# A change to a kernel

A Trainium2 kernel in raw Bass. Each change is traced through the code before it is run; then its result is given, and at the end why.

## The inputs

From the reference program:

~~~python
kernel_name = 'mk_rec_standalone_d1_rec_r8_705aee'
_drawn_inputs = setup_inputs
def setup_inputs(seed: int=0):
    np.random.seed(seed)
    _w = jnp.asarray
    def _rec_inputs():
        import jax
        import jax.numpy as jnp
        _rk = jax.random.key(seed)
        r_input = jax.random.randint(jax.random.fold_in(_rk, 1), (512, 200), 23, 149997, jnp.int32)
        return r_input
    r_input = _rec_inputs()
    def _L0_rec_setup():
        import jax, jax.numpy as jnp
        import numpy as np
        NTOKEN = 18750
        NINP = 64
        NHID = 2 * NINP
        NEDGE = 300000
        B, L = (64, 200)
        def gcn_conv(x, W, b, src, dst, n):
            h = x @ W
            deg = jnp.zeros((n,), h.dtype).at[dst].add(1.0) + 1.0
            dinv = jax.lax.rsqrt(deg)
            norm = dinv[src] * dinv[dst]
            agg = jax.ops.segment_sum(h[src] * norm[:, None], dst, num_segments=n)
            return agg + h * (dinv * dinv)[:, None] + b
        key = jax.random.key(seed)
        ks = jax.random.split(key, 8)
        def xavier(k, shape):
            scale = (2.0 / (shape[0] + shape[1])) ** 0.5
            return scale * jax.random.normal(k, shape, jnp.float32)
        emb = xavier(ks[0], (NTOKEN, NINP)).at[0].set(0.0)
        W1 = xavier(ks[1], (NINP, NHID))
        b1 = jnp.zeros((NHID,), jnp.float32)
        W2 = xavier(ks[2], (NHID, NINP))
        b2 = jnp.zeros((NINP,), jnp.float32)
        edge_index = jax.random.randint(ks[3], (2, NEDGE), 0, NTOKEN, dtype=jnp.int32).astype(jnp.int64)
        inp = jax.random.randint(ks[4], (B, L), 0, NTOKEN, dtype=jnp.int32).astype(jnp.int64)
        input_timestamp = jax.random.randint(ks[5], (B, L), 0, 37500, dtype=jnp.int32).astype(jnp.int64)
        return {'emb': emb, 'W1': W1, 'b1': b1, 'W2': W2, 'b2': b2, 'input': inp, 'input_timestamp': input_timestamp, 'edge_index': edge_index}
    _L0_rec_all = _L0_rec_setup()
    _L0_rec_in = {k: v for k, v in _L0_rec_all.items() if k in ('emb', 'W1', 'b1', 'W2', 'b2', 'input_timestamp', 'edge_index')}
    del _L0_rec_all
    return {'r_input': r_input, 'L0_rec_emb': _L0_rec_in['emb'], 'L0_rec_W1': _L0_rec_in['W1'], 'L0_rec_b1': _L0_rec_in['b1'], 'L0_rec_W2': _L0_rec_in['W2'], 'L0_rec_b2': _L0_rec_in['b2'], 'L0_rec_input_timestamp': _L0_rec_in['input_timestamp'], 'L0_rec_edge_index': _L0_rec_in['edge_index']}
def setup_inputs(seed=0):
    import zlib
    import numpy as np
    out = dict(_drawn_inputs(seed))
    spreads = {'L0_rec_b1': (0.0, 0.1), 'L0_rec_b2': (0.0, 0.1)}
    factors = {'L0_rec_emb': 8.0, 'L0_rec_W1': 8.0}
    for name, (base, spread) in spreads.items():
        noise = np.random.default_rng([zlib.crc32(name.encode()), seed]).standard_normal(out[name].shape)
        drawn = base * np.exp(spread * noise) if base else spread * noise
        out[name] = jnp.asarray(drawn.astype(out[name].dtype))
    for name, factor in factors.items():
        out[name] = (out[name] * factor).astype(out[name].dtype)
    return out
~~~

## The kernel

This version passes the check below. Parts that the changes do not touch are left out, as marked.

~~~python
import struct
from contextlib import ExitStack
import concourse.bass as bass
from concourse import mybir
ALU = mybir.AluOpType
ACT = mybir.ActivationFunctionType
AX = mybir.AxisListType
F32 = mybir.dt.float32
BF16 = mybir.dt.bfloat16
I32 = mybir.dt.int32
I16 = mybir.dt.int16
P = 128
NODES, F, HID, EDGES = 18750, 64, 128, 300000
# ... lines 14 to 23 left out
BLOCKS = -(-NODES // P)
BB = 8
NBATCH = 19
PADB = BB * NBATCH
FULLB = NODES // P
TAIL = NODES - FULLB * P
PARTS = 3
ROW = PARTS * F
ARENA = 260 * ROW
CHUNKS, SB = 5, 16
COLS = (1 << SB) // P
ALL = CHUNKS * COLS
FOUR = 4 * COLS
ROWS = ALL // P
EC = 2352
EFULL = EDGES // P
EREST = EDGES - EFULL * P
ECOLS = EFULL + 2
NOWHERE = 19000
NOSRC = 32767
# ... lines 44 to 53 stand in the diff
ROOM, QROW = 32, 64
SEEN = 3 * QROW
UNIT, OU = 4, 64
PER_Q = (QROW - ROOM) // UNIT
PER_CELL = WIN * PER_Q
HALF_U = OU // 2
OT = 2 * SPE
BT = 8
HB = BT // 2
NB = -(-ST // BT)
# ... lines 64 to 69 left out
DEEP = 3
# ... lines 71 to 81 left out
NROWS = BLOCKS * P
# ... lines 83 to 96 left out
def gcn_program(nc, r_input, emb, w1, b1, w2, b2, edges, out):
# ... lines 98 to 100 left out
    over = nc.dram_tensor("over", (GT * P, PER_CELL), F32, kind="Internal").ap()
    table1 = nc.dram_tensor("table1", (BLOCKS * P, ROW), BF16, kind="Internal").ap()
# ... lines 103 to 105 left out
    with ctx:
        def sb(name, shape, dt):
            return ctx.enter_context(nc.sbuf_tensor(name, shape, dt))
        def sem(name):
            return ctx.enter_context(nc.semaphore(name))
        arena = sb("arena", [P, ARENA], BF16)
        xtab = arena[:, 0:PADB * ROW]
        xtab4 = xtab.rearrange("p (b a f) -> p b a f", a=PARTS, f=F)
        acc = arena[:, PADB * ROW:PADB * ROW + 2 * PADB * F].bitcast(F32)
        acc3 = acc.rearrange("p (b f) -> p b f", f=F)
# ... lines 116 to 152 left out
        iorep = sb("iorep", [P, BLOCKS, TT], BF16)
        oh = sb("oh", [P, max(BLOCK_BUFS * BLOCKS * HH, DEEP * BT * SUP * P)], BF16)
        grow_t = sb("grow_t", [P, max(STEP_BUFS * P * HH, DEEP * BT * ROW)], BF16)
        steps_oh = grow_t[:, 0:STEP_BUFS * P * HH].rearrange("p (s e) -> p s e", s=STEP_BUFS)
        block_oh = oh[:, 0:BLOCK_BUFS * BLOCKS * HH].rearrange("p (s e) -> p s e", s=BLOCK_BUFS)
# ... lines 158 to 164 left out
        res = sb("res", [P, 2, BB * F], F32)
        zt = res
# ... lines 167 to 194 left out
        dinv = sb("dinv", [P, PADB], F32)
        deg = sb("deg", [P, PADB], F32)
        nwt = sb("nwt", [P, PADB], F32)
        diff = sb("diff", [P, P], F32)
        stepsum = sb("stepsum", [P, PADB], F32)
        colf = sb("colf", [P, P], F32)
        rowf = sb("rowf", [P, 1], F32)
        ident = sb("ident", [P, P], F32)
        ident_h = sb("ident_h", [P, P], BF16)
        ones = sb("ones", [P, P], BF16)
        onesf = sb("onesf", [P, P], F32)
        minus_h = onesf[:, 0:P // 2].bitcast(BF16)
        zero = sb("zero", [P, BLOCKS], BF16)
# ... lines 208 to 214 left out
        w12 = sb("w12", [P, P], F32)
# ... lines 216 to 227 left out
        lrow = sb("lrow", [P, F], F32)
        fill = res[:, :, :].rearrange("p n f -> p (n f)")[:, 0:FILL * F]
        xblk = stepsum[:, :]
        xsrc = sb("xsrc", [P, 1], I32)
        xdsf = sb("xdsf", [P, 1], F32)
        xoh = diff[:, 0:P // 2].bitcast(BF16)
        xends = sb("xends", [1, 2], F32)
        xends_i = sb("xends_i", [1, 2], I32)
# ... lines 236 to 241 stand in the diff
        w_in = sem("w_in")
        req_in = sem("req_in")
        iotas = sem("iotas")
        const = sem("const")
        hist_oh = sem("hist_oh")
        hist_mm = sem("hist_mm")
        hist_steps = sem("hist_steps")
        hist_lanes = sem("hist_lanes")
        nlo_ready = sem("nlo_ready")
        counted = sem("counted")
        step = sem("step")
        deg_steps = sem("deg_steps")
        deg_ready = sem("deg_ready")
        root = sem("root")
        scaled = sem("scaled")
        hi_done = sem("hi_done")
        mid_done = sem("mid_done")
        lo_done = sem("lo_done")
# ... lines 260 to 309 left out
        x_oh = sem("x_oh")
        x_mm = sem("x_mm")
        x_chain = sem("x_chain")
        held = sem("held")
        setup_mm = sem("setup_mm")
        w_turned = sem("w_turned")
        w_made = sem("w_made")
        node_tr = sem("node_tr")
# ... lines 318 to 323 stand in the diff
        unit_hi = sem("unit_hi")
        unit_res = sem("unit_res")
        unit_mid = sem("unit_mid")
        unit_lo = sem("unit_lo")
        tab1_out = [sem(f"tab1_out{n}") for n in range(UR)]
        tab_in = [sem(f"tab_in{n}") for n in range(4)]
        x_sums = sem("x_sums")
        x_out = sem("x_out")
# ... lines 332 to 344 left out
        PIECES = [(0, 37), (37, 74), (74, 110), (110, BLOCKS)]
        steps = []
        turns = []
        done, cur, other = 0, k_b, k_a
        CUT = 3 * COLS
        def cut_last():
            what, stride, src, dst, before, wide, cut = steps[-1]
            assert what == "exchange" and stride < COLS
            steps[-1] = (what, stride, src, dst, before, wide, CUT)
            return done + (0 if cut else 2)
        for k in range(1, SB + 1):
# ... lines 356 to 358 left out
            for bit in range(k - 1, -1, -1):
# ... lines 360 to 364 left out
                if fresh:
                    done = cut_last()
                    turns.append((done, cur, CHUNKS))
# ... lines 368 to 372 left out
        for k in range(SB + 1, SB + 4):
            done = cut_last()
            turns.append((done, cur, CHUNKS if k == SB + 1 else 4))
# ... lines 376 to 391 left out
            turns.append((done, cur, wide // COLS))
# ... lines 393 to 400 left out
        TURNED = [sum(t[2] for t in turns[:n]) for n in range(len(turns) + 1)]
        HALVES_AT, upto = [], AT_ONCE
        for i, what in enumerate(steps):
            n = PER_TURN if what[0] in ("from_l", "from_t", "units") else PER_STEP[i % len(PER_STEP)]
            HALVES_AT.append(range(min(upto, HALVES), min(upto + n, HALVES)))
            upto += n
        TURN_STEP = [i for i, what in enumerate(steps) if what[0] in ("from_l", "from_t", "units")]
        BUILT = [HALVES_AT[i].start for i in TURN_STEP]
        LAST_TURN = BUILT.index(HALVES)
# ... lines 410 to 439 left out
        LATE = [sl for sl in range(SPE) if close_batch(sl) - 2 < LISTED]
# ... lines 441 to 460 left out
        PLAN, MINI = zip(*(planned(layer) for layer in range(2)))
        ITEMS = [[item for now in plan for item in now] for plan in PLAN]
# ... lines 463 to 538 left out
        def bank_plan(layer):
            last = {bank: (0, 0, ("half", -1)) for bank in (0, 1, 4, 5, 6, 7)}
# ... lines 541 to 543 left out
            def take(j, who, until):
                nonlocal count
                bank = min((b for b in last if last[b][1] <= j), key=lambda b: last[b][0])
# ... lines 547 to 559 left out
        HALF_BANK, GUEST_BANK = zip(*(bank_plan(layer) for layer in range(2)))
        GUEST_BANK[0][("turn", 0)] = (7, None)
        def b3(x):
            return x.rearrange("p (b f) -> p b f", f=F)
# ... lines 564 to 572 left out
        def _(sp):
# ... lines 574 to 582 left out
            sp.dma_start(b2r[:, :], b2.rearrange("(a f) -> a f", a=1).to_broadcast([P, F])).then_inc(w_in, 16)
# ... lines 584 to 588 left out
            sp.dma_start(acc3[:, 0:FULLB, :], emb[0:FULLB * P, :].rearrange("(b p) f -> p b f", p=P)).then_inc(emb_in, 16)
            sp.dma_start(acc3[0:TAIL, FULLB, :], emb[FULLB * P:NODES, :]).then_inc(emb_in, 16)
            for g in range(NBATCH):
                sp.wait_ge(lo_done, g + 1)
                sp.dma_start(table[g * BB * P:(g + 1) * BB * P, :].rearrange("(b p) f -> p b f", p=P),
                             xtab[:, g * BB * ROW:(g + 1) * BB * ROW].rearrange("p (b f) -> p b f", f=ROW)).then_inc(tab_out, 16)
# ... lines 595 to 615 left out
            def unit_out(layer, u, b, n):
# ... lines 617 to 620 left out
                else:
                    sp.wait_ge(unit_x, NU + u + 1)
                    sp.wait_ge(tab1_out[u % UR], rows_out(u, u % UR))
                    for b1, n1, row in stores(b, n):
                        sp.dma_start(nodes[row:row + n1 * P, :].rearrange("(b p) f -> p b f", p=P),
                                     acc3[:, b1:b1 + n1, :]).then_inc(tab1_out[u % UR], 16)
            rows = out.rearrange("a b f -> (a b) f").rearrange("(p r t) f -> p r (t f)", p=P, t=FILL)
            def fill_part(i):
                if i == 0:
                    sp.wait_ge(tab1_out[LAST_UNIT % UR], rows_out(LAST_UNIT + 1, LAST_UNIT % UR))
                    sp.dma_start(lrow[:, :], nodes[LAST_AT:LAST_AT + 1, :].to_broadcast([P, F])).then_inc(last_in, 16)
# ... lines 632 to 634 left out
            def sources_in(layer, p):
# ... lines 636 to 639 left out
                sp.dma_start(srow[:, p % SBUFS, 0:n * P],
                             srel[p * BT:p * BT + n, :].rearrange("t e -> (t e)").rearrange("(a x) -> a x", a=1)
                             .to_broadcast([P, n * P])).then_inc(srow_in[p % SBUFS], 16)
# ... lines 643 to 673 left out
        def _(pool):
# ... lines 675 to 747 left out
            for layer in range(2):
                rows_of = (table, table1)[layer]
                if layer == 0:
                    pool.wait_ge(tab_out, 16 * NBATCH)
# ... lines 752 to 755 left out
                for half, what, n, q in ISSUED[layer]:
# ... lines 757 to 770 left out
                    else:
# ... lines 772 to 774 left out
                        kind, blk, part = ITEMS[layer][n]
# ... lines 776 to 791 left out
                with pool.If(many >= 1):
# ... lines 793 to 808 left out
                    else:
                        for b, n, rows in NODE_ROWS:
                            pool.dma_start(nodes[rows:rows + n * P, :].rearrange("(b p) f -> p b f", p=P),
                                           acc3[:, b:b + n, :]).then_inc(x_out, 16)
                        pool.wait_ge(x_out, X_ROWS)
                        pool.dma_start(fill.rearrange("p (t f) -> p t f", f=F),
                                       nodes[LAST_AT:LAST_AT + 1, :].unsqueeze(1).to_broadcast([P, FILL, F])).then_inc(x_out, 16)
                        pool.wait_ge(x_out, X_ROWS + 16)
                        pool.dma_start(result.rearrange("(p r t) f -> p r (t f)", p=P, t=FILL),
                                       fill.unsqueeze(1).to_broadcast([P, RT // FILL, FILL * F])).then_inc(x_out, 16)
                        pool.wait_ge(x_out, X_ROWS + 32)
                        pool.sem_inc(round_done, 1)
                        with pool.Fori(0, RCOLS // ROUND) as r:
                            pool.wait_ge(out_idx, r + 1)
                            pool.sem_inc(held, 1)
                            for t in range(ROUND):
                                pool.indirect_dma_start(
                                    out=acc[:, t * F:(t + 1) * F], out_offset=None, in_=nodes,
                                    in_offset=bass.IndirectOffsetOnAxis(ap=oidx[:, 0, t:t + 1], axis=0)).then_inc(gathered[t // OG], 16)
                            for q in range(QG):
                                pool.wait_ge(gathered[q], (r + 1) * (16 * OG) + 16 * ring_used(2, q))
                                pool.sem_inc(held, 1)
                                for t in range(q * OG, (q + 1) * OG):
                                    pool.indirect_dma_start(
                                        out=result, out_offset=bass.IndirectOffsetOnAxis(ap=oidx[:, 1, t:t + 1], axis=0),
                                        in_=acc[:, t * F:(t + 1) * F], in_offset=None,
# ... lines 835 to 842 left out
        def _(act):
            act.wait_ge(setup_mm, 1)
            act.wait_ge(w_in, 64)
            act.activation(w1t[:, 0:F], psum[6][:, 0:F], ACT.Copy).then_inc(w_turned, 1)
            act.activation(w1t[:, F:2 * F], psum[6][:, 0:F], ACT.Copy).then_inc(w_turned, 1)
            act.activation(b1r[:, :], b1r[:, :], ACT.Copy, scale=b1s[:, 0:1]).then_inc(w_turned, 1)
            act.wait_ge(setup_mm, 3)
            act.activation(w12[0:F, 0:F], psum[5][0:F, 0:F], ACT.Copy).then_inc(w_made, 1)
            act.activation(w12[F:2 * F, F:2 * F], psum[5][F:2 * F, 0:F], ACT.Copy).then_inc(w_made, 1)
            act.activation(c12[:, :], psum[4][:, 0:F], ACT.Copy).then_inc(w_made, 1)
            act.wait_ge(nlo_ready, 1)
            act.activation(first_sign[:, :], nlo[:, 0:1], ACT.Sign)
            def lanes(lo, up):
                for s, n in enumerate(LANES_BY_ACT):
                    if lo <= n < up:
                        if s >= STEP_BUFS:
                            act.wait_ge(hist_mm, LANES_BY_ACT[s - STEP_BUFS] + 1)
                        for t in range(HH):
# ... lines 861 to 885 stand in the diff
            for what, k, src, dst, before, wide, cut in steps:
                if what in ("from_l", "from_t", "units"):
                    lanes(lanes_before(n_turn - 1) if n_turn else 0, lanes_before(n_turn))
                    if what != "from_l":
                        for c in range(turns[n_turn][2]):
                            to = dst[:, c * COLS:(c + 1) * COLS]
                            if k == SB + 1 and c == 4:
                                to = k_e[:, :]
                            if what == "units" and k == SB + 3 and c:
                                to = turns[n_turn][1][:, c * COLS:(c + 1) * COLS]
# ... lines 896 to 902 stand in the diff
                    weigh_after(n_turn)
                    n_turn += 1
            for n in (1, 3):
                act.wait_ge(lead_mm, n + 1)
                act.activation(v_row[:, n * COLS:(n + 1) * COLS], psum[n][:, :], ACT.Copy).then_inc(lead_act, 1)
            def rank(g, half):
                span = slice(half * TILES // 2, (half + 1) * TILES // 2)
                n = (g - 1) * 2 + half
# ... lines 911 to 919 left out
            for layer in range(2):
                for j in range(NB + LAG):
                    if j < NB:
                        act.wait_ge(ymm, layer * NB + j + 1 - DEEP + FREE)
                        for h in range(HB):
                            act.wait_ge(gmm, HB * layer * NB + HB * j + h + 1)
                            act.activation(grow[:, (layer * NB + j) % DEEP, h * 2 * ROW:(h + 1) * 2 * ROW],
                                           psum[HALF_BANK[layer][HB * j + h][0]][:, 0:2 * ROW],
                                           ACT.Copy).then_inc(evac, 1)
                    if layer and j == FILL_FROM - 3:
                        act.wait_ge(last_in, 16)
                        act.activation(fill.rearrange("p (t f) -> p t f", f=F), lrow[:, :].unsqueeze(1).to_broadcast([P, FILL, F]),
                                       ACT.Copy).then_inc(fill_ready, 1)
                    if layer == 0 and 1 <= j < RANKED:
                        rank(EARLY + (j - 1) // 2, (j - 1) % 2)
                    if layer == 0:
                        for u, b, n in units_at(0, j - 3):
# ... lines 937 to 939 left out
                            act.activation(xpart[:, u % UR, 0:n, 0, :], acc3[:, b:b + n, :], ACT.Copy).then_inc(unit_hi, 1)
                        for u, b, n in units_at(0, j - 5):
                            act.wait_ge(unit_res, u + 1)
                            act.activation(xpart[:, u % UR, 0:n, 1, :], b3(xres[:, u % UR, 0:n * F]), ACT.Copy).then_inc(unit_mid, 1)
        @block.tensor
        def _(pe):
# ... lines 946 to 950 left out
            pe.transpose(psum[6][:, 0:F], w1s[:, :], ident[0:F, 0:F]).then_inc(setup_mm, 1)
            pe.wait_ge(w_turned, 3)
            pe.matmul(psum[5][:, 0:F], w1t[:, :], w2s[:, :], start=True, stop=True).then_inc(setup_mm, 1)
            pe.matmul(psum[4][:, 0:F], b1r[:, :], w2s[:, :], start=True, stop=True).then_inc(setup_mm, 1)
            def count_half(n):
                blk = block_oh[:, n % BLOCK_BUFS, :].rearrange("p (s j t) -> p s j t", s=HH // TT, t=TT)
                pe.wait_ge(hist_oh, n + 1)
                if n in LANES_BY_DVE:
                    s = LANES_BY_DVE.index(n)
                    lane = lane_oh[:, s % LANE_BUFS, :].rearrange("p (s j t) -> p s j t", s=HH // TT, t=TT)
                    pe.wait_ge(hist_lanes, s + 1)
                else:
                    s = LANES_BY_ACT.index(n)
# ... lines 964 to 1014 stand in the diff
                if EV[n][1]:
                    pe.wait_ge(ev_act, EV[n][1])
                for c in range(units):
                    if c * COLS == CUT:
                        pe.wait_ge(k_stage, ready)
                    for q in range(COLS // P):
# ... lines 1021 to 1030 stand in the diff
            for c in range(CHUNKS):
                for q in range(4):
                    for h in range(2):
                        mm = pe.matmul(psum[c][:, q * P:(q + 1) * P], lead_h[:, h, 4 * c + q:4 * c + q + 1].to_broadcast([P, P]),
                                       ident_h[:, :], start=(h == 0), stop=(h == 1))
                mm.then_inc(lead_mm, 1)
            def turn_cells(g):
                pe.wait_ge(rel_ready, g + 1)
                bank, before = GUEST_BANK[0][("turn", g)]
                if g:
                    bank_free(*before)
                pe.transpose(psum[bank][:, 0:P], turn_row[:, g % 2, :], ident[:, :]).then_inc(cell_tr, 1)
# ... lines 1043 to 1055 left out
            for layer in range(2):
                tab_seen = [0]
                def table_to(blk):
                    while layer and tab_seen[0] < len(PIECES) and blk >= (PIECES[tab_seen[0] - 1][1] if tab_seen[0] else 0):
# ... lines 1060 to 1062 left out
                for i, item in enumerate(ITEMS[layer]):
                    out_of[item] = i % OHRING
                place = {item: i for i, item in enumerate(ITEMS[layer])}
                def gather(j, t):
                    c = j * BT + t
                    w = c % CELLS
                    table_to(min(w * WIN + WIN, BLOCKS) - 1)
                    bank = psum[HALF_BANK[layer][HB * j + t // 2][0]]
                    for q in range(WIN):
                        mm = pe.matmul(bank[q * ROOM:(q + 1) * ROOM, t % 2 * ROW:(t % 2 + 1) * ROW],
                                       s_oh[:, j % SBUFS, t * P + q * ROOM:t * P + (q + 1) * ROOM],
                                       xtab[:, (w * WIN + q) * ROW:(w * WIN + q + 1) * ROW], start=True, stop=True)
                    if t % 2:
                        mm.then_inc(gmm, 1)
                def sums(sl, k):
                    return py[sl % 2][:, k * ROW:(k + 1) * ROW]
                def own_rows(sl):
                    b = first_block(sl)
                    table_to(min(b + SUP, BLOCKS) - 1)
# ... lines 1082 to 1086 left out
                def surplus(j):
                    mini = []
                    for item in PLAN[layer][j]:
                        kind, blk, n = item
                        if kind == "o":
                            u = rows_in(item)
                            for k in range(SUP):
                                mm = pe.matmul(sums(blk, k), ooh[:, out_of[item], k * P:(k + 1) * P], zring[:, u, :],
                                               start=False, stop=False)
                            mm.then_inc(zmm, 1)
                        else:
                            mini.append(item)
                    if mini:
                        pe.wait_ge(flag_ready, 1)
                        bank, before = GUEST_BANK[layer][("mini", LATE.index(MINI[layer][j]))]
                        bank_free(*before)
                        pt = psum[bank]
                        ring = [rows_in(item) for item in mini]
                        for k in range(SUP):
                            for n, u in enumerate(ring):
                                mm = pe.matmul(pt[:, k * ROW:(k + 1) * ROW], ooh[:, out_of[mini[n]], k * P:(k + 1) * P], zring[:, u, :],
                                               start=(n == 0), stop=(n == 1))
                                if k == SUP - 1:
                                    mm.then_inc(zmm, 1)
                def scatter(j, t):
# ... lines 1112 to 1117 left out
                    for k in range(SUP):
                        mm = pe.matmul(sums(sl, k), dwin[:, (layer * NB + j) % DEEP, t, k * P:(k + 1) * P],
                                       grow[:, (layer * NB + j) % DEEP, t * ROW:(t + 1) * ROW],
                                       start=False, stop=(w == CELLS - 1 and k == SUP - 1))
                    if t == BT - 1 or c == ST - 1:
                        mm.then_inc(ymm, 1)
# ... lines 1124 to 1132 left out
                for j in range(NB):
                    pe.wait_ge(d_ready, layer * NB + j + 1)
                    if layer == 0:
# ... lines 1136 to 1138 left out
                        if j == OVER_AT:
                            pe.wait_ge(o_ready, 1)
                            pe.wait_ge(targets_ready, GT)
                            bank, before = GUEST_BANK[0][("over", 0)]
                            bank_free(*before)
                            for h in range(2):
                                mm = pe.transpose(psum[bank][:, h * SPE:(h + 1) * SPE], o_keys[0:SPE, h * P:(h + 1) * P], ident[0:SPE, 0:SPE])
                            mm.then_inc(o_tr, 1)
                        if j == FLAG_AT:
                            pe.wait_ge(bad_ready, 1)
                            pe.wait_ge(o_sources, 1)
                            bank, before = GUEST_BANK[0][("flag", 0)]
                            bank_free(*before)
                            pe.matmul(psum[bank][:, 0:1], ones[:, :], bad_h[:, :], start=True, stop=True).then_inc(bad_mm, 1)
# ... lines 1153 to 1163 left out
                with pe.If(many >= 1):
                    pe.wait_ge(x_keys, 16 * (layer + 1))
                    for c in range(CHUNKS):
                        for q in range(4):
                            mm = pe.transpose(psum[c][:, q * P:(q + 1) * P], k_a[:, c * COLS + q * P:c * COLS + (q + 1) * P], ident[:, :])
                        mm.then_inc(x_turn, 1)
                    with pe.Fori(0, ALL) as t:
                        pe.wait_ge(x_idx, t + (layer * ALL + 1))
                        pe.transpose(psum[7][0:1, 0:P], xdsf[:, 0:1], ident[:, :]).then_inc(x_tr, 1)
# ... lines 1173 to 1177 left out
                        with pe.Fori(0, s + 1) as j:
                            visits.add()
                            pe.wait_ge(x_oh, visits.value())
                            for a in range(PARTS):
                                mm = pe.matmul(psum[6][:, 0:F], xoh, zring[:, 0, a * F:(a + 1) * F],
                                               start=(a == 0), stop=(a == PARTS - 1))
                            mm.then_inc(x_mm, 1)
# ... lines 1185 to 1187 left out
        def _(dve):
# ... lines 1189 to 1192 left out
            def note(ins):
                at[0] += 1
                ins.then_inc(step, 1)
            def link(ins):
                at[0] += 1
                ins.then_inc(step, 1)
                dve.wait_ge(step, at[0])
            def compared(to, d, m, n):
                return dve.tensor_tensor(to.rearrange("p (s j t) -> p s j t", s=HH // TT, t=TT),
                                         iorep[:, 0:m, :].unsqueeze(1).to_broadcast([P, HH // TT, m, TT]),
                                         d[:, n * HH:(n + 1) * HH].rearrange("p (s t) -> p s t", t=TT).unsqueeze(2)
                                         .to_broadcast([P, HH // TT, m, TT]), ALU.is_equal)
            def one_hots(n):
                if n >= BLOCK_BUFS:
                    dve.wait_ge(hist_mm, n - BLOCK_BUFS + 1)
                compared(block_oh[:, n % BLOCK_BUFS, :], dhi, BLOCKS, n).then_inc(hist_oh, 1)
                if n in LANES_BY_DVE:
                    s = LANES_BY_DVE.index(n)
                    if s >= LANE_BUFS:
                        dve.wait_ge(hist_mm, LANES_BY_DVE[s - LANE_BUFS] + 1)
# ... lines 1213 to 1215 left out
            dve.memset(acc[:, FULLB * F:], 0.0)
# ... lines 1217 to 1220 left out
            dve.memset(zero[:, :], 0.0)
            dve.memset(w12[:, :], 0.0)
            dve.memset(ones[:, :], 1.0)
            dve.memset(onesf[:, :], 1.0)
            dve.memset(deg[:, :], 1.0)
# ... lines 1226 to 1231 left out
            link(dve.tensor_scalar(ident[:, :], colf[:, :], rowf[:, 0:1], None, ALU.is_equal))
            link(dve.tensor_copy(ident_h[:, :], ident[:, :]))
            dve.tensor_tensor(diff[:, 1:P], ident[:, 1:P], ident[:, 0:P - 1], ALU.subtract)
            link(dve.tensor_tensor(diff[:, 0:1], ident[:, 0:1], ident[:, P - 1:P], ALU.add))
# ... lines 1236 to 1243 left out
            note(dve.tensor_scalar(minus[:, :], bound[:, :], -1.0, 0.5, ALU.mult, ALU.add))
# ... lines 1245 to 1247 left out
            note(dve.tensor_scalar(lowest[:, :], lowest[:, :], 16, None, ALU.logical_shift_left))
# ... lines 1249 to 1260 left out
            for n in range(AT_ONCE // 2):
# ... lines 1262 to 1265 left out
            made = k_b[:, 0:ECOLS]
# ... lines 1267 to 1271 left out
            link(dve.scalar_tensor_tensor(out=made.bitcast(I32), in0=srce, scalar=9, in1=key_b,
                                          op0=ALU.logical_shift_left, op1=ALU.bitwise_or))
            link(dve.tensor_copy(k_b[:, ECOLS:ALL], k_b[:, ECOLS - 1:ECOLS].to_broadcast([P, ALL - ECOLS])))
            dve.wait_ge(iotas, 4 + SB - 6)
            link(dve.tensor_scalar(sgn_t[:, 6, :], sgn_t[:, 6, :], odd[:, 0:1], None, ALU.add))
            for sgn in (sgn_t[:, 6:7, :], sgn_l):
                link(dve.tensor_scalar(sgn[:, :, :], sgn[:, :, :], 1.0, -2.0, ALU.is_equal, ALU.mult))
                link(dve.tensor_scalar(sgn[:, :, :], sgn[:, :, :], 1.0, None, ALU.add))
            for n in range(AT_ONCE // 2, AT_ONCE):
# ... lines 1281 to 1294 stand in the diff
                if i == 4:
                    dve.wait_ge(root, 1)
                    link(dve.reciprocal(dinv[:, :], nwt[:, :]))
                    link(dve.tensor_tensor(nwt[:, :], dinv[:, :], dinv[:, :], ALU.mult))
                    link(dve.tensor_tensor(nwt[:, :], nwt[:, :], deg[:, :], ALU.mult))
                    link(dve.tensor_scalar(nwt[:, :], nwt[:, :], -0.5, 1.5, ALU.mult, ALU.add))
                    link(dve.tensor_tensor(dinv[:, :], dinv[:, :], nwt[:, :], ALU.mult))
                    note(dve.memset(dinv[:, BLOCKS:PADB], 0.0))
                    link(dve.tensor_scalar(dinv[:, FULLB:BLOCKS], rowf[:, :], float(TAIL), dinv[:, FULLB:BLOCKS], ALU.is_lt, ALU.mult))
                    dve.sem_inc(scaled, 1)
            def requests(n):
# ... lines 1306 to 1316 left out
                elif n == 2:
                    link(dve.tensor_scalar(t1.bitcast(F32), req[:, :], float(LAST), None, ALU.is_lt))
                    note(dve.tensor_scalar(pbase[:, :], rowf[:, :], float(RT), None, ALU.mult))
# ... lines 1320 to 1324 left out
                elif n == RND1:
# ... lines 1326 to 1331 left out
                    note(dve.tensor_scalar(bad[:, BAD_REQ:BAD_REQ + 1], top8[:, 0:1], 0.0, None, ALU.is_gt))
# ... lines 1333 to 1336 left out
            n_turn, came = 0, None
            for i, (what, k, src, dst, before, wide, cut) in enumerate(steps):
# ... lines 1339 to 1343 left out
                if what == "sign":
                    a, b = (x.rearrange("p (g j) -> p g j", j=P) for x in (src, dst))
                    dve.tensor_tensor(b, a, sgn_t[:, k:k + 1, :].to_broadcast([P, ALL // P, P]), ALU.mult).then_inc(k_stage, 1)
# ... lines 1347 to 1362 left out
                else:
                    requests(n_turn)
                    n_turn += 1
                    def came(c0, c1, n=n_turn - 1, k=k, dst=dst, rows=what == "from_l"):
                        if rows:
                            for c in range(c0, c1):
                                dve.wait_ge(turned, TURNED[n] + c + 1)
                                to, sgn = dst[:, c * COLS:(c + 1) * COLS], sgn_l[:, k - 8, :]
                                if k == SB and c in (1, 3):
                                    dve.scalar_tensor_tensor(out=to, in0=psum[c][:, 0:COLS], scalar=-1.0, in1=sgn,
                                                             op0=ALU.mult, op1=ALU.mult).then_inc(ev_dve, 1)
                                else:
                                    dve.tensor_tensor(to, psum[c][:, 0:COLS], sgn, ALU.mult).then_inc(ev_dve, 1)
# ... lines 1376 to 1378 left out
                    if not cut:
                        dve.wait_ge(ev_act, EV[n_turn][1])
# ... lines 1381 to 1389 left out
            dve.wait_ge(lo_done, NBATCH)
# ... lines 1391 to 1513 left out
            def prepare(j):
# ... lines 1515 to 1532 left out
                if j == OVER_AT + 2:
# ... lines 1534 to 1536 left out
                    to, low8, none = sidx[:, :], k_e[:, 0:OT].bitcast(I32), k_e[:, OT:2 * OT]
# ... lines 1538 to 1550 left out
            for layer in range(2):
# ... lines 1552 to 1561 left out
                def late_out(sl):
                    pt = psum[GUEST_BANK[0][("mini", LATE.index(sl))][0]]
                    b = first_block(sl)
                    dve.wait_ge(zmm, RING + max(i for i, item in enumerate(ITEMS[0]) if item[:2] == ("m", sl)) + 1)
# ... lines 1566 to 1576 left out
                def units_step(j):
                    for u, b, n in units_at(layer, j - 1):
# ... lines 1579 to 1584 left out
                        for blk in range(b, b + n):
                            made = dve.scalar_tensor_tensor(out=acc3[:, blk, :], in0=acc3[:, blk, :], scalar=dinv[:, blk:blk + 1],
                                                            in1=add[:, :], op0=ALU.mult, op1=ALU.add)
                        made.then_inc(unit_x if layer else unit_sum, 1)
                    if layer:
                        return
                    for u, b, n in units_at(layer, j - 2):
                        dve.wait_ge(unit_sum, u + 1)
                        dve.tensor_tensor(acc3[:, b:b + n, :], acc3[:, b:b + n, :],
                                          dinv[:, b:b + n].unsqueeze(2).to_broadcast([P, n, F]), ALU.mult).then_inc(unit_x, 1)
# ... lines 1595 to 1609 left out
                def item_one_hot(item):
                    kind, blk, n = item
# ... lines 1612 to 1616 left out
                for j in range(NB):
# ... lines 1618 to 1621 left out
                    for c in range(j * BT, min((j + 1) * BT, ST)):
                        made = dve.tensor_scalar(dwin[:, (layer * NB + j) % DEEP, c % BT, :], io_h[:, :], dl[:, c:c + 1], None, ALU.is_equal)
                    made.then_inc(d_ready, 1)
# ... lines 1625 to 1635 left out
                with dve.If(many >= 1):
# ... lines 1637 to 1658 left out
                    for c in range(CHUNKS):
# ... lines 1660 to 1662 left out
                        to = k_b[:, c * COLS:(c + 1) * COLS]
# ... lines 1664 to 1674 left out
                    with dve.Fori(0, ALL) as t:
# ... lines 1676 to 1687 left out
                        first = dve.value_load(xends_i[0:1, 0:1], min_val=0, max_val=PADB - 1)
# ... lines 1689 to 1750 left out
~~~

## The check

Each version is built for the chip and then run in the instruction-level simulator with its race detector on. The run must end, and the outputs must be finite and agree with the reference within bounds. A version can fail by a data race, a semaphore race, a deadlock, NaN or inf, wrong values, a read of memory that it has not written, or a refusal by the build. The simulator fills memory that was never written with NaN and refuses most reads of bytes that still belong to an earlier tile. The race detector takes semaphore waits and drains, with what follows from them, as order. Queue order serves between TensorE's matmuls and transposes, except in the row-tile case below; on another engine it does not order a compute instruction's write after an earlier compute instruction's read, whatever the distance. It also counts as data races, when nothing orders them, two engines on one PSUM bank and 32-partition quadrant, reads included; two matmuls from different row tiles of one tiling mode into one bank and quadrant; and two Pool instructions in which different Q7 cores both read or both write the same 16 partitions, the cores being counted from each operand's start partition. A wait on an engine's compute instruction covers its earlier compute instructions. Most reads of SBUF or PSUM bytes last written under another tensor's name are refused, padding included.

## Change 1, to the kernel above

~~~diff
--- before.py
+++ after.py
@@ -44,10 +44,10 @@
 HH = 8
 TT = 2
 HALVES = EC // HH
-LANES_BY_DVE = [n for n in range(HALVES) if n % 6 == 5]
-LANES_BY_ACT = [n for n in range(HALVES) if n % 6 != 5]
+LANES_BY_DVE = [n for n in range(HALVES) if n % 5 == 4]
+LANES_BY_ACT = [n for n in range(HALVES) if n % 5 != 4]
 BLOCK_BUFS, LANE_BUFS, STEP_BUFS = 5, 2, 4
-AT_ONCE, PER_STEP, PER_TURN = 8, (2, 2, 2, 1), 2
+AT_ONCE, PER_STEP, PER_TURN = 8, (2,), 1
 SUP, SPE, WIN = 2, 74, 4
 CELLS = 37
 ST = SPE * CELLS
@@ -236,6 +236,7 @@
         xspan = sb("xspan", [1, 1], I32)
         psum = [ctx.enter_context(nc.psum_tensor(f"ps{i}", [P, 512], F32)) for i in range(8)]
         py = psum[2:4]
+        by_steps, by_lanes = psum[7][:, 0:BLOCKS], psum[7][:, 256:256 + BLOCKS]
         emb_in = sem("emb_in")
         dst_in = sem("dst_in")
         src_in = sem("src_in")
@@ -318,6 +319,7 @@
         node_zt = sem("node_zt")
         node_mm = sem("node_mm")
         node_x = sem("node_x")
+        node_h = sem("node_h")
         rest_mm = sem("rest_mm")
         unit_sum = sem("unit_sum")
         unit_x = sem("unit_x")
@@ -861,25 +863,35 @@
                             last_step = act.activation(steps_oh[:, s % STEP_BUFS, t * P:(t + 1) * P], colf[:, :], ACT.Sign,
                                                        bias=nlo[:, n * HH + t:n * HH + t + 1])
                         last_step.then_inc(hist_steps, 1)
+            def node_products(n):
+                if n < NBATCH:
+                    act.wait_ge(node_tr, n + 1)
+                    act.activation(zt[:, n % 2, :], psum[5][:, :], ACT.Copy).then_inc(node_zt, 1)
+                if n:
+                    act.wait_ge(node_mm, n)
+                    act.activation(acc[:, (n - 1) * BB * F:n * BB * F], psum[6][:, :], ACT.Copy).then_inc(node_h, 1)
+            def mid_and_low(g):
+                parts = xtab4[:, g * BB:(g + 1) * BB, :, :]
+                act.wait_ge(rest_mm, 2 * g + 1)
+                act.activation(parts[:, :, 1, :], b3(psum[5][:, :]), ACT.Copy).then_inc(mid_done, 1)
+                act.wait_ge(rest_mm, 2 * g + 2)
+                act.activation(parts[:, :, 2, :], b3(psum[6 + g % 2][:, :]), ACT.Copy).then_inc(lo_done, 1)
             def weigh(g):
-                blocks = range(g * BB, (g + 1) * BB)
                 parts = xtab4[:, g * BB:(g + 1) * BB, :, :]
-                act.wait_ge(node_tr, g + 1)
-                act.activation(zt[:, g % 2, :], psum[5][:, :], ACT.Copy).then_inc(node_zt, 1)
-                act.wait_ge(node_mm, g + 1)
-                for q, blk in enumerate(blocks):
-                    made = act.activation(acc3[:, blk, :], psum[6][:, q * F:(q + 1) * F], ACT.Copy, scale=dinv[:, blk:blk + 1])
+                act.wait_ge(node_h, g + 1)
+                for blk in range(g * BB, (g + 1) * BB):
+                    made = act.activation(acc3[:, blk, :], acc3[:, blk, :], ACT.Copy, scale=dinv[:, blk:blk + 1])
                 made.then_inc(node_x, 1)
                 act.wait_ge(node_x, g + 1)
                 act.activation(parts[:, :, 0, :], acc3[:, g * BB:(g + 1) * BB, :], ACT.Copy).then_inc(hi_done, 1)
-                act.wait_ge(rest_mm, 2 * g + 1)
-                act.activation(parts[:, :, 1, :], b3(psum[5][:, :]), ACT.Copy).then_inc(mid_done, 1)
-                act.wait_ge(rest_mm, 2 * g + 2)
-                act.activation(parts[:, :, 2, :], b3(psum[6][:, :]), ACT.Copy).then_inc(lo_done, 1)
+                if g:
+                    mid_and_low(g - 1)
             def weigh_after(n):
                 for g in range(NBATCH):
                     if AFTER[g] == n:
                         weigh(g)
+                if n == len(turns) - 1:
+                    mid_and_low(NBATCH - 1)
             def lanes_before(n):
                 return HALVES if n >= LAST_TURN else BUILT[n] - 1
             n_turn = 0
@@ -896,7 +908,10 @@
                             act.wait_ge(turned, TURNED[n_turn] + c + 1)
                             sign = float(SIGNS[k][c]) if what == "units" else 1.0
                             act.activation(to, psum[c][:, 0:COLS], ACT.Copy, scale=sign).then_inc(ev_act, 1)
+                    if n_turn <= LAST_TURN:
+                        node_products(n_turn)
                     if n_turn == LAST_TURN:
+                        node_products(NBATCH)
                         act.wait_ge(deg_ready, 1)
                         act.activation(nwt[:, :], deg[:, :], ACT.Sqrt).then_inc(root, 1)
                         act.wait_ge(scaled, 1)
@@ -964,51 +979,60 @@
                     stp = steps_oh[:, s % STEP_BUFS, :].rearrange("p (t j) -> p t j", j=P)
                     pe.wait_ge(hist_steps, s + 1)
                 for t in range(HH):
-                    one, bank = (lane[:, t // TT, :, t % TT], psum[7]) if n in LANES_BY_DVE else (stp[:, t, :], psum[5])
-                    mm = pe.matmul(bank[:, 0:BLOCKS], one, blk[:, t // TT, :, t % TT], start=False, stop=False)
+                    one, to = (lane[:, t // TT, :, t % TT], by_lanes) if n in LANES_BY_DVE else (stp[:, t, :], by_steps)
+                    mm = pe.matmul(to, one, blk[:, t // TT, :, t % TT], start=False, stop=False)
                 mm.then_inc(hist_mm, 1)
-            def count_end(bank):
-                pe.matmul(bank[:, 0:BLOCKS], ones[:, :], zero[:, :], start=False, stop=True).then_inc(counted, 1)
-            def count_start(bank):
-                pe.matmul(bank[:, 0:BLOCKS], ones[:, :], zero[:, :], start=True, stop=False)
+            def count_edge(first, last):
+                return pe.matmul(psum[7][:, :], ones[:, :], zero[:, 0:1].to_broadcast([P, 512]), start=first, stop=last)
             pe.wait_ge(w_made, 3)
             pe.wait_ge(hist_oh, 1)
-            count_start(psum[5])
-            count_start(psum[7])
+            count_edge(True, False)
             def halves_before(n):
                 return HALVES if n >= LAST_TURN else max(BUILT[n] - 3, 0)
             def degrees():
                 pe.wait_ge(deg_steps, 1)
-                pe.matmul(psum[6][:, 0:BLOCKS], diff[:, :], stepsum[:, 0:BLOCKS], start=True, stop=True).then_inc(setup_mm, 1)
+                pe.matmul(psum[5][:, 0:BLOCKS], diff[:, :], stepsum[:, 0:BLOCKS], start=True, stop=True).then_inc(setup_mm, 1)
+            def node_products(n):
+                if n:
+                    pe.wait_ge(node_zt, n)
+                    if n > 1:
+                        pe.wait_ge(node_h, n - 1)
+                    for q in range(BB // 2):
+                        mm = pe.matmul(psum[6][:, q * P:(q + 1) * P], zt[:, (n - 1) % 2, q * P:(q + 1) * P], w12[:, :], start=True, stop=True)
+                    mm.then_inc(node_mm, 1)
+                if n < NBATCH:
+                    x = acc[:, n * BB * F:(n + 1) * BB * F]
+                    if n == 0:
+                        pe.wait_ge(emb_in, 32)
+                    for q in range(BB // 2):
+                        mm = pe.transpose(psum[5][:, q * P:(q + 1) * P], x[:, q * P:(q + 1) * P], ident[:, :])
+                    mm.then_inc(node_tr, 1)
+            def less_high(bank, g, last):
+                pe.matmul(bank, ident[:, :], acc[:, g * BB * F:(g + 1) * BB * F], start=True, stop=False)
+                pe.wait_ge(hi_done, g + 1)
+                return pe.matmul(b3(bank), minus_h, xtab4[:, g * BB:(g + 1) * BB, 0, :], start=False, stop=last)
+            def less_mid(g):
+                pe.wait_ge(mid_done, g + 1)
+                pe.matmul(b3(psum[6 + g % 2][:, :]), minus_h, xtab4[:, g * BB:(g + 1) * BB, 1, :], start=False, stop=True).then_inc(rest_mm, 1)
             def weigh(g):
-                x = acc[:, g * BB * F:(g + 1) * BB * F]
-                parts = xtab4[:, g * BB:(g + 1) * BB, :, :]
                 if g:
-                    pe.wait_ge(lo_done, g)
-                for q in range(BB // 2):
-                    mm = pe.transpose(psum[5][:, q * P:(q + 1) * P], x[:, q * P:(q + 1) * P], ident[:, :])
-                mm.then_inc(node_tr, 1)
-                pe.wait_ge(node_zt, g + 1)
-                for q in range(BB // 2):
-                    mm = pe.matmul(psum[6][:, q * P:(q + 1) * P], zt[:, g % 2, q * P:(q + 1) * P], w12[:, :], start=True, stop=True)
-                mm.then_inc(node_mm, 1)
-                pe.wait_ge(hi_done, g + 1)
-                pe.matmul(psum[5][:, :], ident[:, :], x, start=True, stop=False)
-                pe.matmul(b3(psum[5][:, :]), minus_h, parts[:, :, 0, :], start=False, stop=True).then_inc(rest_mm, 1)
-                pe.wait_ge(mid_done, g + 1)
-                pe.matmul(psum[6][:, :], ident[:, :], x, start=True, stop=False)
-                pe.matmul(b3(psum[6][:, :]), minus_h, parts[:, :, 0, :], start=False, stop=False)
-                pe.matmul(b3(psum[6][:, :]), minus_h, parts[:, :, 1, :], start=False, stop=True).then_inc(rest_mm, 1)
+                    less_mid(g - 1)
+                pe.wait_ge(node_x, g + 1)
+                less_high(psum[5][:, :], g, True).then_inc(rest_mm, 1)
+                if g > 1:
+                    pe.wait_ge(lo_done, g - 1)
+                less_high(psum[6 + g % 2][:, :], g, False)
             def weigh_after(n):
                 for g in range(NBATCH):
                     if AFTER[g] == n:
                         weigh(g)
+                if n == len(turns) - 1:
+                    less_mid(NBATCH - 1)
             for n, (ready, src, units) in enumerate(turns):
                 for h in range(halves_before(n - 1) if n else 0, halves_before(n)):
                     count_half(h)
                 if n == LAST_TURN:
-                    count_end(psum[5])
-                    count_end(psum[7])
+                    count_edge(False, True).then_inc(counted, 1)
                 pe.wait_ge(k_stage, ready - 2)
                 if EV[n][0]:
                     pe.wait_ge(ev_dve, EV[n][0])
@@ -1021,10 +1045,12 @@
                         mm = pe.transpose(psum[c][:, q * P:(q + 1) * P],
                                           src[:, c * COLS + q * P:c * COLS + (q + 1) * P], ident[:, :])
                     mm.then_inc(turned, 1)
+                if n <= LAST_TURN:
+                    node_products(n)
                 if n == LAST_TURN:
+                    assert n + 1 == NBATCH
+                    node_products(NBATCH)
                     degrees()
-                    pe.wait_ge(emb_in, 32)
-                    pe.wait_ge(scaled, 1)
                 weigh_after(n)
             pe.wait_ge(ev_act, EV[-1][1])
             pe.wait_ge(lead_ready, 1)
@@ -1281,14 +1307,14 @@
                 one_hots(n)
             def deg_step(i):
                 if i == 0:
-                    dve.wait_ge(counted, 2)
-                    link(dve.tensor_copy(stepsum[:, 0:BLOCKS], psum[5][:, 0:BLOCKS]))
+                    dve.wait_ge(counted, 1)
+                    link(dve.tensor_copy(stepsum[:, 0:BLOCKS], by_steps))
                     dve.sem_inc(deg_steps, 1)
-                    note(dve.tensor_scalar(deg[:, 0:BLOCKS], psum[7][:, 0:BLOCKS], 1.0, None, ALU.add))
+                    note(dve.tensor_scalar(deg[:, 0:BLOCKS], by_lanes, 1.0, None, ALU.add))
                     link(dve.tensor_scalar(minus_h, ident[:, :], -1.0, None, ALU.mult))
                 if i == 2:
                     dve.wait_ge(setup_mm, 4)
-                    link(dve.scalar_tensor_tensor(out=deg[:, 0:BLOCKS], in0=psum[6][:, 0:BLOCKS], scalar=0.5, in1=deg[:, 0:BLOCKS],
+                    link(dve.scalar_tensor_tensor(out=deg[:, 0:BLOCKS], in0=psum[5][:, 0:BLOCKS], scalar=0.5, in1=deg[:, 0:BLOCKS],
                                                   op0=ALU.mult, op1=ALU.add))
                     dve.sem_inc(deg_ready, 1)
                     note(dve.tensor_scalar(xblk, it_i[:, 0:PADB], float(P), None, ALU.mult))
~~~

### Trace

**1. The hunks.**
- Constants: every fifth half goes to DVE lanes (was every sixth). `PER_STEP` becomes `(2,)` and `PER_TURN` becomes 1.
- Declarations: `by_steps` and `by_lanes` are two column ranges of bank 7. Semaphore `node_h` is new.
- ACT: `node_products(n)` (bank 5 to `zt`, bank 6 to `acc`), `mid_and_low` and a shorter `weigh`. The products now run at turns 0..LAST_TURN.
- PE: both counts go to bank 7 through `count_edge`; `degrees` moves to bank 5; `node_products`, `less_high` and `less_mid` use banks 5, 6 and 7. The `scaled` wait is removed and the `emb_in` wait moves to turn 0.
- DVE: `counted` is 1, and the operands are `by_steps`, `by_lanes` and bank 5.

**2. Count columns and flags.** BLOCKS = ceil(18750/128) = 147. The ranges are 0..146 and 256..402, inside the 512 fp32 of one bank. `count_edge(True, False)` writes all 512 columns with `start`, which clears the bank's bits and sets them again with zeros as data. Every later `start=False` matmul therefore adds in either range, and no second `start` occurs in bank 7 before the reads. Two chains open at once with separate starts in one bank could lose sums, as the Trainium skill's PSUM page states, but only one start exists here. The final zero product has the same [P,512] shape. Its moving operand `zero[:, 0:1]` broadcast is bf16 and was memset. This closes.

**3. Count rings.** HALVES = 2352/8 = 294. DVE lane halves are 4, 9, ..., 289.
- DVE half n waits `hist_mm` n-4. At turn n it builds half BUILT[n], needing BUILT[n]-4; PE reaches BUILT[n]-3 before that turn's transposes.
- Later steps up to BUILT[n+1]-1 need BUILT[n+1]-5. PE counts to BUILT[n+1]-3 before waiting for `k_stage` of turn n+1.
- ACT lanes go up to half BUILT[n]-2 and look back four ACT halves, at most to half BUILT[n]-6, so they need `hist_mm` BUILT[n]-5 at most.
- The DVE lane ring of 2 looks back ten halves.

No ring closes on itself.

**4. Does `assert n + 1 == NBATCH` hold?** It asks for LAST_TURN = 18, with BUILT[18] = 294 and BUILT[17] < 294. BUILT[17] is 8 + 17 + 2x, with x the non-turn steps before turn 17, so x must be at most 134. An estimate with 136 exchanges and seven sign steps, and turn 17 placed before the last seven exchanges, gives x = 136 and would fail. An additional turn earlier in the list would make it hold. Most of lines 356-372 and lines 376-391, which append steps, are left out, so neither number can be fixed. This remains a risk and is no finding.

**5. Product pipeline on PE and ACT.**
- n = 0: PE waits `emb_in` 32, transposes batch 0 into bank 5, `node_tr` = 1. ACT waits 1, copies to `zt[0]`, `node_zt` = 1. The earlier setup reads of banks 5 and 6 closed with `w_made` 3 and `w_turned` 3.
- n = 1: PE waits `node_zt` 1, multiplies `zt[0]` into bank 6, `node_mm` = 1, then transposes batch 1 into bank 5, already read. ACT copies `zt[1]`, waits `node_mm` 1 and writes product 0 over `acc` batch 0, `node_h` = 1.
- n = 9: PE waits `node_zt` 9 and `node_h` 8, so bank 6's product 7 has been read. ACT overwrites `zt[1]` only after `node_tr` 10, which follows PE's read of `zt[1]` at call 8.
- n = 18, then 19: the last call waits `node_zt` 19 and `node_h` 18 and issues no transpose. ACT's call 19 waits `node_mm` 19 and makes `node_h` 19.

Is `acc` overwritten while PE reads it? `node_mm` n covers the transposes of batch n-1 issued before it. Both sides call in the same turn order, so no wait cycle appears.

**6. Earlier use of `zt` and `acc`.** `zt` is `res`, now written from turn 0. The printed aliases, `fill` and `zt`, have no printed use that early. Aliases in lines 158 to 194 are left out. `acc` already holds the embeddings from SP's loads, and its padding has the DVE memset; `emb_in` 32 covers both loads.

**7. Degrees.** PE signals `counted` 1, and DVE reads both ranges of bank 7 after it. `degrees` writes bank 5 after `node_zt` 19, so ACT's last read of that bank is finished. `setup_mm` reaches 4 as before, and DVE reads bank 5. `deg_ready`, `root` and `scaled` follow; ACT enters them after its own call 19. The removed PE wait on `scaled` is replaced by `node_x` 1, issued by ACT after `scaled`. It also orders `minus_h` and both DVE bank reads before PE's writes.

**8. Weighing.**
- g = 0: ACT scales `acc3` in place after `node_h` 1, `node_x` = 1, then writes the high part after waiting `node_x`. PE puts x minus high in bank 5, `rest_mm` = 1, and the same, left open, in bank 6.
- g = 1: PE `less_mid(0)` waits `mid_done` 1. ACT produces it in `mid_and_low(0)`, after high part 1, which needs nothing from PE beyond the `node_mm` behind `node_h`. `rest_mm` = 2. PE then overwrites bank 5, whose reader was `mid_done` 1, giving `rest_mm` = 3, and fills bank 7, free since step 7. ACT reads bank 6, `lo_done` = 1.
- g = 2: after `less_mid(1)`, `rest_mm` = 4; bank 5 gives 5; `lo_done` 1 frees bank 6.
- g = 18: `rest_mm` = 37; at the last turn `less_mid(18)` waits `mid_done` 19 and gives 38, which ACT awaits as 2·18+2.

The open group in bank 6 or 7 survives because the intervening turn transposes use banks 0 to 4. ACT's reads and PE's writes never share a bank without a wait. The low part is x minus high minus mid, the same arithmetic as before.

**9. Bank 7 afterwards.** `GUEST_BANK[0][("turn", 0)] = (7, None)` lets PE write bank 7 with no bank wait. Its last reader is now ACT's low copy of batch 17. PE waits `rel_ready` 1; DVE waits `lo_done` NBATCH after its steps. The producer of `rel_ready` is left out. If it follows that wait, or lies behind ACT's copies, the access is ordered.

**10. SP stores.** SP waits `lo_done` g+1. ACT wrote the high and mid parts of batch g before that increment, and a wait covers earlier ACT instructions. The high copy of batch g+1 touches another range.

**11. Weighing the findings.** No printed line yields a fault. The open items are the turn number in the assertion, hidden aliases of `res`, and `rel_ready`. The riskiest new access is reuse of banks 6 and 7, closed by `pe.wait_ge(lo_done, g - 1)`; bank 5 is closed by the `mid_done` wait in `less_mid`. A pass is forecast, with a build refusal by the assertion as the main alternative.

Verdict before the run: it passes the check (chance of passing: 72 in 100).

### Result

The version passed the check. It also gave the right result on a Trainium2 chip.

## Why change 1 passed

A near version failed with a data race:

~~~text
PsumBankConflict: PSUM bank conflict (core 0): Activation READ(ps6) and the earlier PE WRITE(ps6) both use PSUM bank 6, partitions 0-31, and nothing orders them: the earlier instruction is PE instruction #2890 and engine Activation is only synchronized with PE instructions through #2889.
Prior Instruction I-19487 :  PE Matmult wait:S[deg_steps]>=1 out=[dt.float32@ps6_set:[[512, 128], [1, 147]]] in=[dt.float32@stepsum_set:[[152, 128], [1, 147]], dt.float32@diff_set:[[128, 128], [1, 128]]] start_tensor_calc=True stop_tensor_calc=True tile_size=(128, 128) tile_position=(0, 0)  update:S[setup_mm]++1
[cut]
~~~

From that version to this one (the hunks that bear on the fault; 2 others are left out):

~~~diff
--- before.py
+++ after.py
@@ -992,5 +992,5 @@
             def degrees():
                 pe.wait_ge(deg_steps, 1)
-                pe.matmul(psum[6][:, 0:BLOCKS], diff[:, :], stepsum[:, 0:BLOCKS], start=True, stop=True).then_inc(setup_mm, 1)
+                pe.matmul(psum[5][:, 0:BLOCKS], diff[:, :], stepsum[:, 0:BLOCKS], start=True, stop=True).then_inc(setup_mm, 1)
             def node_products(n):
                 if n:
@@ -1312,5 +1315,5 @@
                 if i == 2:
                     dve.wait_ge(setup_mm, 4)
-                    link(dve.scalar_tensor_tensor(out=deg[:, 0:BLOCKS], in0=psum[6][:, 0:BLOCKS], scalar=0.5, in1=deg[:, 0:BLOCKS],
+                    link(dve.scalar_tensor_tensor(out=deg[:, 0:BLOCKS], in0=psum[5][:, 0:BLOCKS], scalar=0.5, in1=deg[:, 0:BLOCKS],
                                                   op0=ALU.mult, op1=ALU.add))
                     dve.sem_inc(deg_ready, 1)
~~~

The easiest place to break is `degrees()`. `node_products(NBATCH)` now runs just before it. On ACT, call 19 waits `node_mm` 19 and then reads bank 6 for product 18.

The near version put the degree product in that bank. Its matmul waits only for `deg_steps`, which DVE raises after `counted`, and nothing there depends on ACT's read. The message fits exactly: PE instruction #2890 is the Matmult with `wait:S[deg_steps]>=1` on ps6, and Activation is synchronized only through #2889, which is likely the last matmul of product 18 with its `node_mm` increment. On a chip the write could also destroy product 18 before it is copied (not run).

Here `degrees()` writes `psum[5]`. ACT's last read there is the copy to `zt` of batch 18, which raises `node_zt` to 19, and PE passes `pe.wait_ge(node_zt, n)` with n = 19 before issuing it. DVE reads `psum[5]` after `setup_mm` 4. PE's next writes to the bank wait for `node_x` 1, behind `scaled`.

In the kernel before the change bank 6 was safe: the node products came only after PE's `scaled` wait. The deciding rule, two engines on one bank and quadrant need an order, stands in the PSUM skill page and the message.

The trace in hindsight. The forecast was right. Step 7 decided it: it places the degree product in bank 5 after `node_zt` 19, "so ACT's last read of that bank is finished". It did not say that bank 6 would still be under ACT's read, which the near version's run shows.

Step 4's "x = 136 and would fail" was a guess over left-out lines. The build accepted `assert n + 1 == NBATCH`, so LAST_TURN is 18 and, by that step's own bound, x is at most 134: the estimate of 136 was wrong, though the step left the question open. Step 6 on aliases of `res` and step 9 on `rel_ready` also rested on left-out lines; the pass shows no fault from either in the simulator.

To carry over. When work on a PSUM bank is moved ahead of another use of it, check that the next writer waits for the last reader's own increment or for one that follows behind that read: the `node_mm` that lets ACT read bank 6 does not tell PE that the read is over.
